# Layer norm, decayed gated attention, dense experts, mixture and routed experts

A Trainium2 kernel in raw Bass, and a series of changes to it. Each change is traced through the code, then its result is given.

Block A walks `GROUPS` = 8 groups of 512 tokens: the tensor engine projects, transposes and runs 16 sigmoid-weighted experts, the scalar and vector engines split fp32 values into high and low halves, and the vector and gpsimd engines accumulate into `acc` and then `x1`. The first group and the last are written out, and the middle six run in a `Fori` on each engine. The sync engine loads `x_in` and the weights and stores `x1`, `xn1` and the transposed halves `kT_h` and `kT_l` to DRAM. Block "RBC" reads these back, computes a four-way mixture, routes each token to one of eight experts through slots of 256 rows, and adds the parts up. Named semaphores with running counts order the engines against each other, and double buffers are indexed by `k % 2`, `i % 2` or `ring(g)`.

## The inputs

The reference program's inputs, by name, type and shape:

~~~text
L0_attn_x: float32 [1, 4096, 256]
L0_attn_W_q: float32 [256, 256]
L0_attn_W_k: float32 [256, 256]
L0_attn_W_v: float32 [256, 256]
L0_attn_W_g: float32 [256, 256]
L0_attn_W_o: float32 [256, 256]
L0_attn_log_decay: float32 [256]
L0_ffn_expert_sel: float32 [16, 256]
L0_ffn_keys: float32 [16, 256, 128]
L0_ffn_values: float32 [16, 128, 256]
L1_attn_Wg: float32 [4, 256, 256]
L1_attn_bg: float32 [4, 256]
L1_attn_Wv: float32 [4, 256, 256]
L1_attn_bv: float32 [4, 256]
L1_attn_Wd: float32 [4, 256, 256]
L1_attn_bd: float32 [4, 256]
L1_attn_gate_W: float32 [256, 4]
L1_ffn_gate_w: float32 [8, 256]
L1_ffn_gate_b: float32 [8]
L1_ffn_expert_bias: float32 [8]
L1_ffn_w1: float32 [8, 256, 1024]
L1_ffn_b1: float32 [8, 1024]
L1_ffn_w2: float32 [8, 1024, 256]
L1_ffn_b2: float32 [8, 256]
~~~

## The kernel

This version passes the check below. Parts that the changes do not touch are left out, as marked.

~~~python
import numpy as np
import concourse.bass as bass
from concourse import mybir
F32 = mybir.dt.float32
F32R = mybir.dt.float32r
I32 = mybir.dt.int32
U32 = mybir.dt.uint32
ALU = mybir.AluOpType
ACT = mybir.ActivationFunctionType
AX = mybir.AxisListType
P = 128
T, D = 4096, 256
DC = D // P
GT = 512
GROUPS = T // GT
JT = GT // P
TILES = T // P
E0, H0 = 16, 128
M = 4
MC = M * DC
E1, F1 = 8, 1024
FJ = F1 // P
SLOT = 256
ST = SLOT // P
NSLOT = T // SLOT + E1 - 1
CHUNK = 32
NL = M + E1
VS = D + E0
EPS = 1e-5
B_FIRST = 2
KB = 1024
def build(nc, a, out):
    base = (nc.sbuf_base + 31) // 32 * 32
    class Region:
        def __init__(self, start):
            self.at = start
        def __call__(self, name, shape, dtype):
            t = nc.alloc_sbuf_tensor_at(name, shape, dtype, offset=self.at)
            self.at += (int(np.prod(shape[1:])) * 4 + 31) // 32 * 32
            return t
    def sem(name):
        return nc.alloc_semaphore(name)
# ... lines 43 to 59 left out
    decay = keep("decay", [P, 6], F32)
    WB_h = [[None] * 3 for _ in range(M)]
    WB_l = [[None] * 3 for _ in range(M)]
    for m in range(2):
        for w in range(3):
# ... lines 65 to 98 left out
    PW = {}
    for n in ("q", "k", "g", "v", "o"):
        cols = VS if n == "v" else D
        PW[n] = (ra(f"w{n}_h", [P, DC, cols], F32R), ra(f"w{n}_l", [P, DC, cols], F32R))
    keys_h = ra("keys_h", [P, DC, E0 * H0], F32R)
# ... lines 104 to 176 left out
    ps = nc.alloc_psum_tensor("ps", [P, 8, 512], F32)
    side2 = ps[:, 6:8, :]
    side4 = ps[:, 6:8, :].rearrange("p b (j d) -> p (b j) d", j=2)
    def yb(k, j):
        return ps[:, 2 + 2 * (k % 2) + j // 2, (j % 2) * D:(j % 2 + 1) * D]
    x1_d = nc.dram_tensor("x1_d", (GROUPS, P, JT, D), F32, kind="Internal").ap()
    xn1_d = nc.dram_tensor("xn1_d", (GROUPS, P, JT, D), F32, kind="Internal").ap()
    xT1_d = nc.dram_tensor("xT1_d", (GROUPS, 2, P, DC, GT), F32, kind="Internal").ap()
    comb_d = nc.dram_tensor("comb_d", (M, T), F32, kind="Internal").ap()
    xs_d = nc.dram_tensor("xs_d", (NSLOT * SLOT, D), F32, kind="Internal").ap()
    y_d = nc.dram_tensor("y_d", (NSLOT * SLOT, D), F32, kind="Internal").ap()
# ... lines 188 to 191 left out
    def cpo(w):
        return w.rearrange("(c p) o -> p c o", p=P)
    chunks = {}
    order = []
    def add_chunk(name, src, hi, lo):
        chunks[name] = (len(order), src, hi, lo)
        order.append(name)
    keys_v = cpo(a["keys"])
    vals_v = a["values"].rearrange("e h v -> h e v")
    for n in ("v", "keys0", "vals0", "q", "k", "g", "keys1", "vals1", "o", "keys2", "vals2", "keys3", "vals3"):
        if n.startswith("keys"):
            s = slice(int(n[4]) * 512, int(n[4]) * 512 + 512)
            add_chunk(n, keys_v[:, :, s], keys_h[:, :, s], keys_l[:, :, s])
        elif n.startswith("vals"):
            s = slice(int(n[4]) * 4, int(n[4]) * 4 + 4)
            add_chunk(n, vals_v[:, s, :], vals_h[:, s, :], vals_l[:, s, :])
        else:
            add_chunk(n, cpo(a["w" + n]), PW[n][0][:], PW[n][1][:])
    for m in range(M):
# ... lines 211 to 213 left out
    def staged(name):
        n, src, hi, _ = chunks[name]
        buf = stage if n < n_a_chunks + 6 else stage_b
        d1, d2 = src.shape[1], src.shape[2]
        return buf[:, n % 2, 0:d1 * d2].rearrange("p (a b) -> p a b", a=d1)
    w_in = [sem("w_in0"), sem("w_in1")]
    w_hi, w_lo = sem("w_hi"), sem("w_lo")
    small_in = sem("small_in")
    consts = sem("consts")
    gw_ready = sem("gw_ready")
    mask_p, mask_v = sem("mask_p"), sem("mask_v")
    dec_s = sem("dec_s")
    setup_v = sem("setup_v")
    ticks = sem("ticks")
    z_out = sem("z_out")
    x_ld = sem("x_ld")
    bn0, mvs0, rs0, xn0 = sem("bn0"), sem("mvs0"), sem("rs0"), sem("xn0")
    bn1, mvs1, rs1, xn1s = sem("bn1"), sem("mvs1"), sem("rs1"), sem("xn1s")
    pe0, pe1 = sem("pe0"), sem("pe1")
    acc_iv, acc_ip = sem("acc_iv"), sem("acc_ip")
    side_full, side_hi, side_free = sem("side_full"), sem("side_hi"), sem("side_free")
    sel_ok = sem("sel_ok")
    s_mask, s_hi = sem("s_mask"), sem("s_hi")
    o_gate, o_hi, o_23, sg_ok = sem("o_gate"), sem("o_hi"), sem("o_23"), sem("sg_ok")
    h_full, h_hi, h_lo = sem("h_full"), sem("h_hi"), sem("h_lo")
    y_f01, y_f23 = sem("y_f01"), sem("y_f23")
    acc01, y_23, acc23 = sem("acc01"), sem("y_23"), sem("acc23")
    x1_st, xn1_st, xT1_st = sem("x1_st"), sem("xn1_st"), sem("xT1_st")
    N01 = 2 * E0 + 1
    N23 = E0 + 1
    O_STEP = 10
    USES = ["v01", "v23", "q", "k", "g", "s", "t1", "lg", "o", "op", "t0"]
    HI_USES = ["v01", "v23", "q", "k", "t1", "t0"]
    def use(g, name, first=False):
        names = [u for u in USES if not (first and u in ("t1", "lg"))]
        start = 1 if first else 11 * g - 1
        return start + names.index(name)
    def hi_use(g, name, first=False):
        names = [u for u in HI_USES if not (first and u == "t1")]
        start = 1 if first else 6 * g
        return start + names.index(name)
    def freed(g, name, first=False):
        names = [u for u in USES if u != "op" and not (first and u in ("t1", "lg"))]
        start = 1 if first else 10 * g - 1
        return start + names.index(name) + 1
    def post_use(g, name):
        if isinstance(g, int) and g == GROUPS - 1:
            n = 1 + (name == "lg")
            return use(g, "op") + n, hi_use(g, "t1") + n, freed(g, "o") + n
        return use(g + 1, name), hi_use(g + 1, "t1"), freed(g + 1, name)
    def wait_alone(eng, s, value):
        eng.wait_ge(s, value)
        eng.sem_inc(ticks, 1)
    def mm3(pe, dst, wh, wl, xh, xl, start, stop):
        pe.matmul(dst, wh, xh, start=start, stop=False)
        pe.matmul(dst, wh, xl, start=False, stop=False)
        return pe.matmul(dst, wl, xh, start=False, stop=stop)
    block = nc.Block("A")
    with block:
        FIRST_SPLITS = {0: ["k"], 1: ["g", "keys1"], 2: ["vals1"], 3: ["o"], 4: ["keys2"], 5: ["vals2"],
                        7: ["keys3"], 8: ["vals3"]}
        LAST_SPLITS = {2: ["b00"], 4: ["b01"], 6: ["b02"], 8: ["b10"], 10: ["b11"], 12: ["b12"]}
        PRO_SPLITS = ["v", "keys0", "vals0", "q"]
        @block.sync
        def _(sp):
            sp.dma_start(x_in[:], x_v[0]).then_inc(x_ld, 16)
            def weight(name):
                n, src, _, _ = chunks[name]
                if n >= 2:
                    sp.wait_ge(w_lo, n - 1)
                sp.dma_start(staged(name), src).then_inc(w_in[n % 2], 16)
            def body(g, first, last):
                if not last:
                    wait_alone(sp, acc_iv, g + 1)
                    wait_alone(sp, acc_ip, g + 1)
                    sp.dma_start(x_in[:], x_v[g + 1]).then_inc(x_ld, 16)
                if not first:
                    stores(g - 1)
            def stores(g):
                wait_alone(sp, acc01, N01 * (g + 1))
                wait_alone(sp, acc23, N23 * (g + 1))
                sp.dma_start(x1_d[g], x1[:]).then_inc(x1_st, 16)
                wait_alone(sp, xn1s, JT * (g + 1))
                sp.dma_start(xn1_d[g], xn1[:]).then_inc(xn1_st, 16)
                wait_alone(sp, side_free, post_use(g, "t1")[2])
                sp.dma_start(xT1_d[g, 0], kT_h[:].bitcast(F32)).then_inc(xT1_st, 16)
                sp.dma_start(xT1_d[g, 1], kT_l[:].bitcast(F32)).then_inc(xT1_st, 16)
            for name in order[:n_a_chunks]:
                if name == "g":
                    body(0, True, False)
                weight(name)
            with sp.Fori(1, GROUPS - 1) as g:
                body(g, False, False)
            for name in order[n_a_chunks:n_a_chunks + 6]:
                weight(name)
            body(GROUPS - 1, False, True)
            stores(GROUPS - 1)
            sp.wait_ge(x1_st, 16 * GROUPS)
            sp.wait_ge(xn1_st, 16 * GROUPS)
            sp.wait_ge(xT1_st, 32 * GROUPS)
            sp.wait_ge(z_out, 16)
        @block.gpsimd
        def _(pool):
            pool.memset(ident[:], 0.0).then_inc(consts, 1)
            pool.memset(ones[:], 1.0).then_inc(consts, 1)
            pool.memset(tri[:], 1.0).then_inc(consts, 1)
            pool.memset(zeros[:], 0.0).then_inc(consts, 1)
            pool.memset(neg_half[:], -0.5).then_inc(consts, 1)
            pool.memset(hstate[:], 0.0).then_inc(consts, 1)
            pool.memset(gate_bias[:], 0.0).then_inc(consts, 1)
            pool.wait_ge(consts, 7)
            pool.affine_select(out=ident[:], in_=ident[:], compare_op=ALU.not_equal, fill=1.0, base=0,
                               pattern=[[-1, P]], channel_multiplier=1).then_inc(consts, 1)
            pool.affine_select(out=tri[:], in_=tri[:], compare_op=ALU.is_gt, fill=0.0, base=0,
                               pattern=[[1, P]], channel_multiplier=-1).then_inc(consts, 1)
            pool.iota(diff_i[:], pattern=[[1, P]], base=0, channel_multiplier=-1).then_inc(consts, 1)
            def rstd(mv, veps, rs, mvs, pes, rss, g):
                wait_alone(pool, mvs, JT * (g + 1))
                pool.tensor_scalar(out=veps, in0=mv[:, :, 1], scalar1=EPS, scalar2=1.0, op0=ALU.add,
                                   op1=ALU.mult).then_inc(pes, 1)
                pool.wait_ge(pes, g + 1)
                pool.tensor_tensor(rs[:], veps, neg_half[:], ALU.pow).then_inc(rss, 1)
            rstd(mv0, stats0[:, :, 0], rstd0, mvs0, pe0, rs0, 0)
            pool.wait_ge(mask_v, 1)
            pool.affine_select(out=maskT[:], in_=maskT[:], compare_op=ALU.is_ge, fill=0.0, base=0,
                               pattern=[[1, P]], channel_multiplier=-1).then_inc(mask_p, 1)
            blocks = maskT[:].rearrange("p (b c) -> p b c", c=CHUNK)
            pool.wait_ge(mask_p, 1)
            pool.affine_select(out=blocks, in_=blocks, compare_op=ALU.is_ge, fill=0.0, base=0,
                               pattern=[[-CHUNK, P // CHUNK], [0, CHUNK]], channel_multiplier=1).then_inc(mask_p, 1)
            pool.wait_ge(mask_p, 2)
            pool.affine_select(out=blocks, in_=blocks, compare_op=ALU.is_ge, fill=0.0, base=CHUNK - 1,
                               pattern=[[CHUNK, P // CHUNK], [0, CHUNK]], channel_multiplier=-1).then_inc(mask_p, 1)
            def body(g, first, last):
                if not first:
                    pool.wait_ge(acc23, N23 * g)
                pool.wait_ge(xn0, JT * (g + 1))
                pool.tensor_tensor(acc[:, 2:4, :], x_in[:, 2:4, :], xn[:, 2:4, :], ALU.add).then_inc(acc_ip, 1)
                pool.wait_ge(acc_ip, g + 1)
                n = 0
                for k in range(E0):
                    pool.wait_ge(y_23, 2 * (E0 * g + k + 1))
                    pool.wait_ge(acc23, N23 * g + n)
                    if k == E0 - 1 and not first:
                        pool.wait_ge(x1_st, 16 * g)
                    dst = x1 if k == E0 - 1 else acc
                    pool.tensor_tensor(dst[:, 2:4, :], acc[:, 2:4, :], ytmp[:, k % 2, :, :], ALU.add).then_inc(acc23, 1)
                    n += 1
                    if k == 1 and not first:
                        rstd(mv1, stats1[:, :, 0], rstd1, mvs1, pe1, rs1, g - 1)
                    if k == 8 and not last:
                        rstd(mv0, stats0[:, :, 0], rstd0, mvs0, pe0, rs0, g + 1)
                    if k == O_STEP:
                        pool.wait_ge(o_23, g + 1)
                        pool.wait_ge(acc23, N23 * g + n)
                        pool.tensor_tensor(acc[:, 2:4, :], acc[:, 2:4, :], otmp[:], ALU.add).then_inc(acc23, 1)
                        n += 1
            body(0, True, False)
            with pool.Fori(1, GROUPS - 1) as g:
                body(g, False, False)
            body(GROUPS - 1, False, True)
            rstd(mv1, stats1[:, :, 0], rstd1, mvs1, pe1, rs1, GROUPS - 1)
        @block.scalar
        def _(act):
# ... lines 378 to 380 left out
            act.dma_start(ebias[:], a["expert_bias"].rearrange("(o n) -> o n", o=1).to_broadcast((P, E1))).then_inc(small_in, 16)
            act.wait_ge(consts, 7)
            for j in range(JT):
                act.dma_start(gate_bias[:, j, M:NL], a["gate_b"].rearrange("(o n) -> o n", o=1).to_broadcast((P, E1))).then_inc(small_in, 16)
# ... lines 385 to 389 left out
            def split(name):
                n, _, hi, _ = chunks[name]
                act.wait_ge(w_in[n % 2], 16 * (n // 2 + 1))
                act.activation(hi, staged(name), ACT.Copy).then_inc(w_hi, 1)
            def relu_hi(g, k, first):
                act.wait_ge(h_full, E0 * g + k + 1)
                if not (first and k < 2):
                    act.wait_ge(y_f23, E0 * g + k - 1)
                act.activation(hT_h[:, k % 2, :], ps[:, k % 2, :], ACT.Relu).then_inc(h_hi, 1)
            def t_hi(n, dst, g):
                act.wait_ge(side_full, n + 1)
                act.activation(dst, side2, ACT.Copy).then_inc(side_hi, 1)
            def values(g, half, first):
                n = use(g, "v01" if half == 0 else "v23", first)
                act.wait_ge(side_full, n + 1)
                act.activation(sel[:, 2 * half:2 * half + 2, :], side2[:, :, D:VS], ACT.Sigmoid).then_inc(sel_ok, 1)
                act.activation(v_h[:, 2 * half:2 * half + 2, :], side2[:, :, 0:D], ACT.Copy).then_inc(side_hi, 1)
            def body(g, first, last):
                if first:
                    splits = FIRST_SPLITS
                else:
                    splits = LAST_SPLITS if last else {}
                relu_hi(g, 0, first)
                if not first:
                    act.wait_ge(acc01, N01 * g)
                values(g, 0, first)
                relu_hi(g, 1, first)
                values(g, 1, first)
                for k in range(E0):
                    if 1 <= k < E0 - 1:
                        relu_hi(g, k + 1, first)
                    if k == E0 - 2 and not last:
                        t_hi(use(g, "t0", first), xT_h[:], g)
                    act.wait_ge(y_f23, E0 * g + k + 1)
                    if not (first and k < 2):
                        act.wait_ge(acc23, N23 * g + k - 1 + (1 if k - 2 >= O_STEP else 0))
                    if k == 0:
                        act.wait_ge(sel_ok, 2 * (g + 1))
                    for j in (2, 3):
                        act.activation(ytmp[:, k % 2, j - 2, :], yb(k, j), ACT.Copy,
                                       scale=sel[:, j, k:k + 1]).then_inc(y_23, 1)
                    if k == 1:
                        t_hi(use(g, "q", first), qT_h[:], g)
                    if k == 2:
                        if not first:
                            act.wait_ge(xT1_st, 32 * (g - 1)) if not isinstance(g, int) or g > 1 else None
                        t_hi(use(g, "k", first), kT_h[:], g)
                    if k == 3:
                        act.wait_ge(side_full, use(g, "g", first) + 1)
                        act.activation(sig_g[:], side2, ACT.Sigmoid).then_inc(side_free, 1)
                    if k == 4:
                        act.wait_ge(s_mask, g + 1)
                        act.activation(s_h[:], s32[:], ACT.Copy).then_inc(s_hi, 1)
                    if k == 5 and not first:
                        t_hi(use(g, "t1"), kT_h[:], g)
                    if k == 7:
                        act.wait_ge(o_gate, g + 1)
                        act.activation(qT_h[:], sig_g[:], ACT.Copy).then_inc(o_hi, 1)
                    if k == O_STEP:
                        act.wait_ge(side_full, use(g, "op", first) + 1)
                        if not first:
                            act.wait_ge(acc23, N23 * (g - 1) + O_STEP + 2)
                        act.activation(otmp[:], side4[:, 2:4, :], ACT.Copy).then_inc(o_23, 1)
                    for name in splits.get(k, []):
                        split(name)
            split("v")
            t_hi(0, xT_h[:], 0)
            for name in PRO_SPLITS[1:]:
                split(name)
            body(0, True, False)
            with act.Fori(1, GROUPS - 1) as g:
                body(g, False, False)
            body(GROUPS - 1, False, True)
            act.wait_ge(xT1_st, 32 * (GROUPS - 1))
            t_hi(post_use(GROUPS - 1, "t1")[0], kT_h[:], GROUPS)
        @block.vector
        def _(dve):
            made = [0]
            def setup(ins):
                made[0] += 1
                ins.then_inc(setup_v, 1)
                dve.wait_ge(setup_v, made[0])
            def split(name):
                n, _, hi, lo = chunks[name]
                dve.wait_ge(w_hi, n + 1)
                dve.tensor_tensor(lo, staged(name), hi.bitcast(F32), ALU.subtract).then_inc(w_lo, 1)
            def ln_stats(x, st, mv, bn, mvs, g):
                for j in range(JT):
                    dve.bn_stats(st[:, j, :], x[:, j, :]).then_inc(bn, 1)
                wait_alone(dve, bn, JT * (g + 1))
                for j in range(JT):
                    dve.bn_aggr(mv[:, j, :], st[:, j, :]).then_inc(mvs, 1)
            def ln_norm(dst, x, mv, rs, rss, done, g):
                dve.wait_ge(rss, g + 1)
                for j in range(JT):
                    dve.tensor_scalar(out=dst[:, j, :], in0=x[:, j, :], scalar1=mv[:, j, 0:1],
                                      scalar2=rs[:, j:j + 1], op0=ALU.subtract, op1=ALU.mult).then_inc(done, 1)
            def lo_of(n, nh, dst, hi, src):
                dve.wait_ge(side_hi, nh + 1)
                dve.tensor_tensor(dst, src, hi.bitcast(F32), ALU.subtract).then_inc(side_free, 1)
            def relu_lo(g, k):
                dve.wait_ge(h_hi, E0 * g + k + 1)
                dve.scalar_tensor_tensor(out=hT_l[:, k % 2, :], in0=ps[:, k % 2, :], scalar=0.0,
                                         in1=hT_h[:, k % 2, :].bitcast(F32), op0=ALU.max,
                                         op1=ALU.subtract).then_inc(h_lo, 1)
            def body(g, first, last):
                if first:
                    splits = FIRST_SPLITS
                else:
                    splits = LAST_SPLITS if last else {}
                relu_lo(g, 0)
                lo_of(use(g, "v01", first), hi_use(g, "v01", first), v_l[:, 0:2, :], v_h[:, 0:2, :], side2[:, :, 0:D])
                relu_lo(g, 1)
                dve.wait_ge(xn0, JT * (g + 1))
                dve.tensor_tensor(acc[:, 0:2, :], x_in[:, 0:2, :], xn[:, 0:2, :], ALU.add).then_inc(acc_iv, 1)
                lo_of(use(g, "v23", first), hi_use(g, "v23", first), v_l[:, 2:4, :], v_h[:, 2:4, :], side2[:, :, 0:D])
                dve.wait_ge(sel_ok, 2 * g + 2)
                dve.wait_ge(acc_iv, g + 1)
                n = 0
                for k in range(E0):
# ... lines 510 to 514 left out
                    if k == E0 - 1 and not first:
                        dve.wait_ge(x1_st, 16 * g)
                    dst = x1 if k == E0 - 1 else acc
                    if k > 0:
                        dve.wait_ge(acc01, N01 * g + n)
                    for j in (0, 1):
                        dve.scalar_tensor_tensor(out=dst[:, j, :], in0=yb(k, j), scalar=sel[:, j, k:k + 1],
                                                 in1=acc[:, j, :], op0=ALU.mult, op1=ALU.add).then_inc(acc01, 1)
                        n += 1
                    if k == 1:
# ... lines 525 to 537 left out
                    if k == 5:
                        dve.wait_ge(s_hi, g + 1)
                        dve.tensor_tensor(s_l[:], s32[:], s_h[:].bitcast(F32), ALU.subtract).then_inc(side_free, 1)
                        if not first:
                            lo_of(use(g, "t1"), hi_use(g, "t1"), kT_l[:], kT_h[:], side2)
                    if k == 6 and not first:
                        gate_logits(g - 1)
# ... lines 545 to 547 left out
                    if k == 8:
                        dve.wait_ge(o_hi, g + 1)
                        dve.tensor_tensor(qT_l[:], sig_g[:], qT_h[:].bitcast(F32), ALU.subtract).then_inc(side_free, 1)
                        if not last:
                            dve.wait_ge(x_ld, 16 * (g + 2))
                            ln_stats(x_in, stats0, mv0, bn0, mvs0, g + 1)
                    if k == O_STEP:
                        dve.wait_ge(side_full, use(g, "op", first) + 1)
                        dve.wait_ge(acc01, N01 * g + n)
                        dve.tensor_tensor(acc[:, 0:2, :], side4[:, 0:2, :], acc[:, 0:2, :], ALU.add).then_inc(acc01, 1)
                        n += 1
                        if not last:
                            dve.wait_ge(acc_ip, g + 1)
                            ln_norm(xn, x_in, mv0, rstd0, rs0, xn0, g + 1)
                    for name in splits.get(k, []):
                        split(name)
            def ln1_stats(g):
                dve.wait_ge(acc23, N23 * (g + 1))
                dve.wait_ge(acc01, N01 * (g + 1))
                ln_stats(x1, stats1, mv1, bn1, mvs1, g)
            def ln1_norm(g):
                if not (isinstance(g, int) and g == 0):
                    dve.wait_ge(xn1_st, 16 * g)
                ln_norm(xn1, x1, mv1, rstd1, rs1, xn1s, g)
            def gate_logits(g):
                dve.wait_ge(side_full, post_use(g, "lg")[0] + 1)
                dve.tensor_tensor(logits[:, bass.ds(g * JT, JT), :], ps[:, 6, 0:JT * NL].rearrange("p (j n) -> p j n", j=JT),
                                  gate_bias[:], ALU.add).then_inc(side_free, 1)
            dve.wait_ge(x_ld, 16)
            ln_stats(x_in, stats0, mv0, bn0, mvs0, 0)
            ln_norm(xn, x_in, mv0, rstd0, rs0, xn0, 0)
            split("v")
            lo_of(0, 0, xT_l[:], xT_h[:], side2)
            dve.wait_ge(dec_s, 1)
            for b in range(1, 5):
                setup(dve.tensor_tensor(decay[:, b:b + 1], decay[:, b - 1:b], decay[:, b - 1:b], ALU.mult))
            dve.wait_ge(consts, 10)
            for b in range(5):
                setup(dve.tensor_scalar(out=bit_i[:], in0=diff_i[:], scalar1=b, scalar2=1, op0=ALU.arith_shift_right,
                                        op1=ALU.bitwise_and))
                setup(dve.tensor_copy(bit_f[:], bit_i[:]))
                setup(dve.tensor_scalar(out=nbit_f[:], in0=bit_f[:], scalar1=-1.0, scalar2=1.0, op0=ALU.mult,
                                        op1=ALU.add))
                power = maskT if b == 0 else bit_f
                setup(dve.scalar_tensor_tensor(out=power[:], in0=bit_f[:], scalar=decay[:, b:b + 1], in1=nbit_f[:],
                                               op0=ALU.mult, op1=ALU.add))
# ... lines 594 to 606 left out
            ln1_norm(g)
            lo_of(*post_use(g, "t1")[:2], kT_l[:], kT_h[:], side2)
            gate_logits(g)
        @block.tensor
        def _(pe):
            def transposes(src, n):
                for c in range(DC):
                    for j in range(JT):
                        last = pe.transpose(side2[:, c, j * P:(j + 1) * P], src[:, j, c * P:(c + 1) * P], ident[:])
                last.then_inc(side_full, 1)
            def body(g, first, last):
                def ready(name):
                    pe.wait_ge(side_free, freed(g, name, first))
                def weights(name):
                    if first:
                        pe.wait_ge(w_lo, chunks[name][0] + 1)
# ... lines 623 to 631 left out
                def down(k):
                    weights(f"vals{k // 4}")
                    pe.wait_ge(h_lo, E0 * g + k + 1)
                    for half, done in ((0, y_f01), (1, y_f23)):
                        if not (first and k < 2):
                            if half == 0:
                                pe.wait_ge(acc01, N01 * g + 2 * (k - 1) + (1 if k - 2 >= O_STEP + 1 else 0))
                            else:
                                pe.wait_ge(y_23, 2 * (E0 * g + k - 1))
                        for j in (2 * half, 2 * half + 1):
# ... lines 642 to 661 left out
                def values(half):
                    weights("v")
                    for j in (0, 1):
                        last_mm = rows_times(side2[:, j, 0:VS], xT_h, xT_l, 2 * half + j, *PW["v"])
                    last_mm.then_inc(side_full, 1)
                pe.wait_ge(side_free, 1 if first else freed(g - 1, "t0") if not isinstance(g, int) or g > 1 else freed(0, "t0", True))
                up(0)
                values(0)
# ... lines 670 to 672 left out
                for k in range(E0):
# ... lines 674 to 697 left out
                    if k == 7:
                        ready("s" if first else "lg")
                        for c in range(DC):
                            for j in range(JT):
# ... lines 702 to 710 left out
                    if k == E0 - 3 and not last:
                        pe.wait_ge(xn0, JT * (g + 2))
                        pe.wait_ge(o_23, g + 1)
                        pe.wait_ge(acc01, N01 * g + 2 * (O_STEP + 1) + 1)
                        transposes(xn, 0)
            def post_transposes(g):
                pe.wait_ge(xn1s, JT * (g + 1))
                if isinstance(g, int) and g == GROUPS - 1:
                    pe.wait_ge(o_23, g + 1)
                    pe.wait_ge(acc01, N01 * (g + 1))
                else:
                    pe.wait_ge(side_free, freed(g + 1, "s"))
                transposes(xn1, 0)
            def post_logits(g):
                pe.wait_ge(side_free, post_use(g, "t1")[2])
                for j in range(JT):
                    s = slice(j * P, (j + 1) * P)
# ... lines 728 to 732 left out
                last_mm.then_inc(side_full, 1)
            pe.wait_ge(consts, 8)
            pe.wait_ge(xn0, JT)
            transposes(xn, 0)
# ... lines 737 to 764 left out
    def zero(g):
        return isinstance(g, int) and g == 0
    def ring(g):
        return g % 2
    with nc.Block("RBC") as block:
        @block.sync
        def _(sp):
            def load_x1T(g):
                if not zero(g):
                    wait_alone(sp, x1T_in, 32 * g)
                if not (isinstance(g, int) and g < 2):
                    wait_alone(sp, b_full, 3 * MC * (g - 1))
                for part in (0, 1):
                    sp.dma_start(x1T[:, bass.ds(ring(g), 1), part, :, :].bitcast(F32),
                                 xT1_d[bass.ds(g, 1), part].rearrange("a p c t -> p a c t")).then_inc(x1T_in, 16)
# ... lines 780 to 787 left out
            def body(g, last=False):
                if not last:
                    load_x1T(g + 1)
                    if not zero(g):
                        load_comb(g + 1)
                if not zero(g):
                    wait_alone(sp, fin_ok, g)
                    if not (isinstance(g, int) and g == 1):
                        sp.dma_start(out_v[bass.ds(g - 1, 1)].rearrange("a p j d -> p (a j) d"), res[:]).then_inc(out_st, 16)
                sp.dma_start(x1_b[:], x1_d[bass.ds(g, 1)].rearrange("a p j d -> p (a j) d")).then_inc(x1b_in, 16)
            def load_late(i):
                if i >= 2:
                    sp.wait_ge(wb_lo, i - 1)
                n, src, _, _ = chunks[late[i]]
                sp.dma_start(staged(late[i]), src).then_inc(wb_in[n % 2], 16)
# ... lines 803 to 875 left out
            def body(g):
                pe.wait_ge(x1T_in, 32 * (g + 1))
                for i in range(MC):
                    step(g, i)
                    if zero(g) and i == 1:
                        pe.wait_ge(r_comb, 1)
                        pe.transpose(ps[:, 6, 0:P], combm[:].rearrange("p m t -> p (m t)"), ident[:]).then_inc(r_ct, 1)
                    if zero(g) and i == 3:
                        pe.wait_ge(r_hot, 1)
                        hot = onehot[:].rearrange("p t e -> p (t e)")
                        pe.matmul(ps[:, 7, 0:256], tri[:], hot, start=True, stop=True)
                        pe.matmul(ps[:, 7, 256:512], ones[:], hot, start=True, stop=True).then_inc(r_cum, 1)
                    if i == 2 and not zero(g):
                        to_rows(g - 1)
# ... lines 890 to 949 left out
            def split_late(i):
                name = late[i]
                n = chunks[name][0]
                act.wait_ge(wb_in[n % 2], 16 * (i // 2 + 1))
                act.activation(chunks[name][2], staged(name), ACT.Copy).then_inc(wb_hi, 1)
# ... lines 955 to 967 left out
            def w1_half(s, h):
                if h == 0:
                    act.wait_ge(r1_in, 16 * (s + 1))
                if not zero(s):
                    act.wait_ge(l1_full, FJ // 2 * (s - 1) + 2 * (h + 1))
                f = slice(h * HALF1, (h + 1) * HALF1)
                act.activation(w1_h[:, :, f], raw1[:, :, f], ACT.Copy).then_inc(w1_hi, 1)
            def w2_half(s, h):
                if h == 0:
                    act.wait_ge(r2_in, 16 * (s + 1))
                    if not zero(s):
                        act.wait_ge(l2_full, s)
                j = slice(h * HALF2, (h + 1) * HALF2)
                act.activation(w2_h[:, j, :], raw2[:, j, :], ACT.Copy).then_inc(w2_hi, 1)
            def rows_hi(s):
                act.wait_ge(T_full, s + 1)
                act.activation(sT_h[:].rearrange("p c t -> p (c t)"), ps[:, 6, :], ACT.Copy).then_inc(sT_hi, 1)
# ... lines 985 to 1017 left out
        def _(pool):
# ... lines 1019 to 1024 left out
            def xs(g, i):
                n = MC * g + i
                if not (zero(g) and i < 2):
                    pool.wait_ge(scan_ok, n - 1)
                pool.wait_ge(act_g, 3 * n + 2)
                pool.tensor_tensor(xs_b[:, i % 2, :], act_o[:, i % 2, 0, :], act_o[:, i % 2, 1, :], ALU.mult).then_inc(xs_ok, 1)
            def mix(g, i):
# ... lines 1032 to 1036 left out
                pool.wait_ge(hw_ok, MC * g + i + 1)
                dst = accT if i >= MC - DC else accO
                pool.tensor_tensor(dst[:, c, :], accO[:, c, :], hw_b[:, i % 2, :], ALU.add).then_inc(acc_ok, 1)
            def body(g):
                xs(g, 0)
                for i in range(MC):
                    if i + 1 < MC:
                        xs(g, i + 1)
                    if isinstance(g, int) and g == 1:
                        if i == 0:
                            pool.wait_ge(r_pos, 1)
                            pool.wait_ge(xn_in, 16)
                        for t in range(4 * i, 4 * i + 4):
                            pool.indirect_dma_start(out=xs_d, out_offset=bass.IndirectOffsetOnAxis(ap=pos_i[:, t:t + 1].bitcast(U32), axis=0),
                                                    in_=xn1_all[:, t, :], in_offset=None).then_inc(scat, 16)
                    if i >= DC:
                        mix(g, i)
            for g in range(B_FIRST):
                body(g)
            def w2_half(s, h):
                pool.wait_ge(w2_hi, 2 * s + h + 1)
                j = slice(h * HALF2, (h + 1) * HALF2)
                pool.tensor_tensor(w2_l[:, j, :], raw2[:, j, :], w2_h[:, j, :].bitcast(F32), ALU.subtract).then_inc(w2_lo, 1)
# ... lines 1060 to 1063 left out
            def gather(g, dst, done):
                for j in range(JT):
                    pool.indirect_dma_start(out=dst[:, j, :], out_offset=None, in_=y_d,
                                            in_offset=bass.IndirectOffsetOnAxis(ap=(idx4[:, j:j + 1] if not zero(g) else pos_i[:, j:j + 1]).bitcast(U32), axis=0)).then_inc(done, 16)
            pool.wait_ge(y_st, 16 * NSLOT)
            gather(0, y0, y0_in)
            def gather_before(g):
                wait_alone(pool, fin_ok, g - 1)
                pool.tensor_copy(idx4[:], pos_i[:, bass.ds((g - 1) * JT, JT)]).then_inc(idx_ok, 1)
                wait_alone(pool, idx_ok, g - B_FIRST + 1)
                gather(None, y_b, y_in)
            with pool.Fori(B_FIRST, GROUPS) as g:
                gather_before(g)
# ... lines 1077 to 1079 left out
        def _(dve):
            steps = [0]
            def link(ins):
                steps[0] += 1
                ins.then_inc(r_v, 1)
                dve.wait_ge(r_v, steps[0])
            def split_late(i):
                _, _, hi, lo = chunks[late[i]]
                dve.wait_ge(wb_hi, i + 1)
                dve.tensor_tensor(lo, staged(late[i]), hi.bitcast(F32), ALU.subtract).then_inc(wb_lo, 1)
# ... lines 1090 to 1112 left out
            def choose_expert():
                r = (P, TILES, E1)
                dve.wait_ge(r_io, 3)
                link(dve.tensor_tensor(el[:], logits[:, :, M:NL], ebias[:].unsqueeze(1).to_broadcast(r), ALU.add))
                link(dve.tensor_reduce(rmax[:], el[:], AX.X, ALU.max))
                link(dve.tensor_tensor(rt1[:], el[:], rmax[:].unsqueeze(2).to_broadcast(r), ALU.is_equal))
                link(dve.tensor_tensor(rt1[:], rt1[:], w8[:].unsqueeze(1).to_broadcast(r), ALU.mult))
                link(dve.tensor_reduce(rmax[:], rt1[:], AX.X, ALU.max))
                dve.tensor_tensor(onehot[:], rt1[:], rmax[:].unsqueeze(2).to_broadcast(r), ALU.is_equal).then_inc(r_hot, 1)
            def slot_rows():
                dve.wait_ge(r_cum, 1)
                cum = ps[:, 7, 0:256].rearrange("p (t e) -> p t e", e=E1)
                link(dve.tensor_copy(tot[:], ps[:, 7, 256:512].rearrange("p (t e) -> p e t", e=E1)))
                for e in range(E1):
                    link(dve.tensor_tensor_scan(incl[:, e, :], ones[:, 0:TILES], tot[:, e, :], 0.0, ALU.mult, ALU.add))
                r = (P, E1, T // SLOT)
                link(dve.tensor_tensor(cnt16[:], incl[:, :, TILES - 1:TILES].to_broadcast(r),
                                       k256[:].unsqueeze(1).to_broadcast(r), ALU.is_gt))
                link(dve.tensor_reduce(nsl[:], cnt16[:], AX.X, ALU.add))
                link(dve.tensor_tensor_scan(ends[:], ones[:, 0:E1], nsl[:], 0.0, ALU.mult, ALU.add))
                link(dve.tensor_tensor(nsl[:], ends[:], nsl[:], ALU.subtract))
                link(dve.tensor_tensor(incl[:], incl[:], tot[:], ALU.subtract))
                link(dve.tensor_scalar(out=nsl[:], in0=nsl[:], scalar1=float(SLOT), scalar2=None, op0=ALU.mult))
                link(dve.tensor_tensor(incl[:], incl[:], nsl[:].unsqueeze(2).to_broadcast((P, E1, TILES)), ALU.add))
                link(dve.tensor_tensor(rt1[:], cum, incl[:].rearrange("p e t -> p t e"), ALU.add))
                link(dve.tensor_tensor(rt1[:], rt1[:], onehot[:], ALU.mult))
                link(dve.tensor_reduce(rmax[:], rt1[:], AX.X, ALU.add))
                dve.tensor_copy(pos_i[:], rmax[:]).then_inc(r_pos, 1)
                se = (P, NSLOT + 1, E1)
                link(dve.tensor_tensor(cse[:], ends[:].unsqueeze(1).to_broadcast(se), s_io[:].unsqueeze(2).to_broadcast(se),
                                       ALU.is_le))
                link(dve.tensor_reduce(sef[:], cse[:], AX.X, ALU.add))
                dve.tensor_scalar(out=slot_e[:], in0=sef[:], scalar1=float(E1 - 1), scalar2=None,
                                  op0=ALU.min).then_inc(r_slot, 1)
            def step(g, i):
# ... lines 1148 to 1164 left out
                elif not zero(g):
                    dve.wait_ge(acc_ok, 6 * g)
                dst = accO[:, c, :] if m == 0 else hw_b[:, i % 2, :]
                dve.tensor_tensor(dst, h_b[:, i % 2, :], comb_b[:, bass.ds(ring(g), 1), m, :].rearrange("p a t -> p (a t)"),
                                  ALU.mult).then_inc(hw_ok, 1)
            def total(g):
                dve.wait_ge(x1b_in, 16 * (g + 1))
                dve.wait_ge(fin_full, g + 1)
                if zero(g):
                    dve.tensor_tensor(first_res[:], side4, x1_b[:], ALU.add).then_inc(fin_ok, 1)
                    return
                dve.wait_ge(out_st, 16 * (g - 1))
                dve.tensor_tensor(res[:], side4, x1_b[:], ALU.add).then_inc(fin_sum, 1)
                dve.wait_ge(fin_sum, g)
                dve.wait_ge(y_in, 64 * g)
                dve.tensor_tensor(res[:], res[:], y_b[:], ALU.add).then_inc(fin_ok, 1)
            mixture_weights()
            for i in range(2):
                split_late(i)
            mixture_finish()
            for g in range(B_FIRST):
                for i in range(MC):
                    if g == 0 and i < 4:
                        split_late(i + 2)
                    if g == 0 and i == 0:
                        choose_expert()
                    if g == 0 and i == 4:
                        slot_rows()
                    step(g, i)
                    if g and i == 3:
                        total(g - 1)
            def w1_half(s, h):
                dve.wait_ge(w1_hi, 2 * s + h + 1)
                f = slice(h * HALF1, (h + 1) * HALF1)
                dve.tensor_tensor(w1_l[:, :, f], raw1[:, :, f], w1_h[:, :, f].bitcast(F32), ALU.subtract).then_inc(w1_lo, 1)
            def rows_lo(s):
                dve.wait_ge(sT_hi, s + 1)
                dve.tensor_tensor(sT_l[:].rearrange("p c t -> p (c t)"), ps[:, 6, :],
                                  sT_h[:].rearrange("p c t -> p (c t)").bitcast(F32), ALU.subtract).then_inc(sT_ok, 1)
            def parts(s, q):
                n = FJ // 2 * s + q
                dve.wait_ge(t_ok, 2 * (n + 1))
                j = slice(2 * q, 2 * q + 2)
                dve.tensor_copy(eT_h[:, j, :], t32[:, j, :]).then_inc(e_hi, 1)
                dve.wait_ge(e_hi, n + 1)
                dve.tensor_tensor(eT_l[:, j, :], t32[:, j, :], eT_h[:, j, :].bitcast(F32), ALU.subtract).then_inc(e_ok, 1)
# ... lines 1211 to 1240 left out
def kernel(**inputs):
    import concourse.bacc as bacc
    from concourse.bass_utils import run_bass_kernel_spmd
    def c(x):
        return np.ascontiguousarray(x)
# ... lines 1246 to 1267 left out
    aps = {n: nc.dram_tensor(n, v.shape, mybir.dt.from_np(v.dtype), kind="ExternalInput").ap() for n, v in host.items()}
    out = nc.dram_tensor("out", (1, T, D), F32, kind="ExternalOutput").ap()
# ... lines 1270 to 1273 left out
~~~

## The check

Each version is built for the chip and then run in the instruction-level simulator with its race detector on. The run must end, and the outputs must be finite and agree with the reference within bounds. A version can fail by a data race (a PSUM bank conflict among them), a semaphore race, a deadlock, NaN or inf, wrong values, a read of memory that it has not written, or a refusal by the build. The simulator fills memory that was never written with NaN and refuses most reads of bytes that still belong to an earlier tile.

## Change 1, to the kernel above

~~~diff
--- before.py
+++ after.py
@@ -277,6 +277,8 @@
         @block.sync
         def _(sp):
             sp.dma_start(x_in[:], x_v[0]).then_inc(x_ld, 16)
+            sp.sem_inc(xn1_st, 1)
+            sp.sem_inc(xT1_st, 1)
             def weight(name):
                 n, src, _, _ = chunks[name]
                 if n >= 2:
~~~

The change has the sync engine add 1 to `xn1_st` and 1 to `xT1_st` after the first load of `x_in`, and leaves every wait on these semaphores as it was. Two things are to be checked: whether the `xn1_st` wait in `ln1_norm` still passes only once the earlier store of `xn1` has landed, and whether the `xT1_st` waits still keep writes of `kT_h` behind its store.

Each store of `xn1` adds 16 to `xn1_st`, so with the added 1 the count stands at 17 after group 0. `ln1_norm` for group 1 waits for `16 * g` = 16, which 1 plus 15 completions already gives. That wait can pass while one engine's share of the store is outstanding.

The stores of `kT_h` and `kT_l` add 16 each to `xT1_st`, so group 0 now ends at 1 + 16 + 16 = 33. In scalar group 2, at `k == 2`, the wait is for `32 * (g - 1)` = 32, and `t_hi` then overwrites `kT_h`. The Trainium skill, "DMA: Bandwidth & Descriptors", says that a DMA's engines finish independently and each posts its own +1 after its data. So 32 is met one completion short of 33, before both stores are complete, and part of what they read may still be unread.

The `xn1_st` wait is a second fault of the same size. In `USES` the entry `t1`, which needs `xn1`, follows `k`, so what the scalar engine does at `k == 2` does not use that normalisation.

Verdict: it fails with a semaphore race.

Result: the version failed with a semaphore race.

~~~text
SemaphoreRace: Activation (I-897) waits for semaphore $146 xT1_st >= 32, which can be met part-way through SP (I-268) (incremented it to 17), SP (I-273) (incremented it to 33): on hardware the wait may pass before all of it has landed.
~~~

## Change 2, to the kernel above

~~~diff
--- before.py
+++ after.py
@@ -263,7 +263,7 @@
         return use(g + 1, name), hi_use(g + 1, "t1"), freed(g + 1, name)
     def wait_alone(eng, s, value):
         eng.wait_ge(s, value)
-        eng.sem_inc(ticks, 1)
+        eng.wait_ge(consts, 1)
     def mm3(pe, dst, wh, wl, xh, xl, start, stop):
         pe.matmul(dst, wh, xh, start=start, stop=False)
         pe.matmul(dst, wh, xl, start=False, stop=False)
@@ -284,7 +284,7 @@
                 sp.dma_start(staged(name), src).then_inc(w_in[n % 2], 16)
             def body(g, first, last):
                 if not last:
-                    wait_alone(sp, acc_iv, g + 1)
+                    sp.wait_ge(acc_iv, g + 1)
                     wait_alone(sp, acc_ip, g + 1)
                     sp.dma_start(x_in[:], x_v[g + 1]).then_inc(x_ld, 16)
                 if not first:
~~~

The change replaces the `ticks` increment in `wait_alone` with a wait for `consts` to reach 1, and turns the `acc_iv` wait in the sync `body` into a plain wait. Two things are to be checked: whether the consecutive `acc_iv` and `acc_ip` waits with loop-dependent values can be built inside `Fori`, and whether the `consts` wait separates each `wait_alone` from its successor as the increment did.

In the sync `body` the stream becomes `acc_iv` at `g + 1`, `acc_ip` at `g + 1`, `consts` at 1, then the load of `x_in`. Neighbouring loop-dependent waits are already built inside `Fori`: the gpsimd `body` has `pool.wait_ge(acc23, N23 * g)` directly before `pool.wait_ge(xn0, JT * (g + 1))`. The Trainium skill, "DMA: Bandwidth & Descriptors", says that a semaphore wait happens on the issuing sequencer before dispatch. The load is therefore issued only after both additions that read `x_in` have completed.

`wait_alone` now puts a fixed-threshold wait after each loop-dependent one, so an instruction still stands between `acc01` and `acc23` in `stores`. The threshold is reachable: the first increment of `consts` comes from `pool.memset(ident[:], 0.0)`, which has no wait ahead of it. The first `wait_alone` of the vector engine, in `ln_stats`, can at most wait for that memset. On gpsimd, `pool.wait_ge(consts, 7)` has passed before `rstd` first runs. On sync, `acc_ip` at 1 already implies it. The printed calls in block "RBC" are on sync and gpsimd, which have passed it by then. No circle forms, and every real condition is kept.

Verdict: it passes the check.

Result: the version passed the check.

## Change 3, to the kernel above

~~~diff
--- before.py
+++ after.py
@@ -290,12 +290,12 @@
                 if not first:
                     stores(g - 1)
             def stores(g):
-                wait_alone(sp, acc01, N01 * (g + 1))
-                wait_alone(sp, acc23, N23 * (g + 1))
+                sp.wait_ge(acc01, N01 * (g + 1))
+                sp.wait_ge(acc23, N23 * (g + 1))
                 sp.dma_start(x1_d[g], x1[:]).then_inc(x1_st, 16)
-                wait_alone(sp, xn1s, JT * (g + 1))
+                sp.wait_ge(xn1s, JT * (g + 1))
                 sp.dma_start(xn1_d[g], xn1[:]).then_inc(xn1_st, 16)
-                wait_alone(sp, side_free, post_use(g, "t1")[2])
+                sp.wait_ge(side_free, post_use(g, "t1")[2])
                 sp.dma_start(xT1_d[g, 0], kT_h[:].bitcast(F32)).then_inc(xT1_st, 16)
                 sp.dma_start(xT1_d[g, 1], kT_l[:].bitcast(F32)).then_inc(xT1_st, 16)
             for name in order[:n_a_chunks]:
@@ -328,7 +328,7 @@
                                pattern=[[1, P]], channel_multiplier=-1).then_inc(consts, 1)
             pool.iota(diff_i[:], pattern=[[1, P]], base=0, channel_multiplier=-1).then_inc(consts, 1)
             def rstd(mv, veps, rs, mvs, pes, rss, g):
-                wait_alone(pool, mvs, JT * (g + 1))
+                pool.wait_ge(mvs, JT * (g + 1))
                 pool.tensor_scalar(out=veps, in0=mv[:, :, 1], scalar1=EPS, scalar2=1.0, op0=ALU.add,
                                    op1=ALU.mult).then_inc(pes, 1)
                 pool.wait_ge(pes, g + 1)
~~~

The change replaces `wait_alone` with a plain `wait_ge` throughout `stores` on the sync engine and at the head of `rstd` on the gpsimd engine. Two things are to be checked: whether the adjacent `acc01` and `acc23` waits before the store of `x1` can be built with loop-dependent values, and whether the `mvs` wait in `rstd` can directly precede the `tensor_scalar` inside `Fori`.

`stores` now has `acc01` at `N01 * (g + 1)` directly before `acc23` at `N23 * (g + 1)`. The gpsimd `body` already builds such a pair in a `Fori`: `pool.wait_ge(acc23, N23 * g)` and then `pool.wait_ge(xn0, JT * (g + 1))`. The vector engine's `gate_logits` puts a loop-dependent wait directly before an instruction addressed by `g`, as the stores now do. The counts are unchanged. `acc01` gains 2 in each of 16 steps and 1 at `O_STEP`, which is `N01` = 33; `acc23` gains 16 + 1 = 17. The last increments of a group come from the writes of `x1` at `k == E0 - 1`, so its store follows both halves. The waits for `xn1s` and `side_free` still stand ahead of their own stores.

In `rstd`, `mvs` at `JT * (g + 1)` now stands directly before the `tensor_scalar`. The same function already places `pool.wait_ge(pes, g + 1)` directly before its `pow` instruction, in the same `Fori`. The four `bn_aggr` of a group each add 1 to `mvs`, so `mv` is complete. The statistics those instructions read are finished with too, so writing `veps` over `stats0` or `stats1` is safe. The removed `ticks` increment guarded none of these buffers.

Verdict: it passes the check.

Result: the version passed the check.
